# A change to a kernel

A Trainium2 kernel in raw Bass. Each change is traced through the code before it is run; then its result is given, and at the end why.

## The inputs

From the reference program:

~~~python
kernel_name = 'mk_conv_preact_d1_conv_nchw128_r2_94fca1'
~~~

The reference program's inputs, by name, type and shape:

~~~text
x: float32 [4, 64, 128, 128]
L0_conv_w_qkv: float32 [192, 64]
L0_conv_b_qkv: float32 [192]
L0_conv_w_dw: float32 [192, 1, 3, 3]
L0_conv_b_dw: float32 [192]
L0_conv_temperature: float32 [4, 1, 1]
L0_conv_w_mlp: float32 [64, 64]
L0_conv_b_mlp: float32 [64]
L0_conv_w_proj: float32 [64, 64]
L0_conv_b_proj: float32 [64]
~~~

## The kernel

This version passes the check below.

~~~python
from contextlib import ExitStack
import numpy as np
import concourse.bass as bass
from concourse import mybir
ALU = mybir.AluOpType
ACT = mybir.ActivationFunctionType
F32 = mybir.dt.float32
F16 = mybir.dt.float16
AX_X = mybir.AxisListType.X
ABSMAX = bass.bass_isa.ReduceOp.absmax
B, C, H, W = 4, 64, 128, 128
HEADS, WS = 4, 8
HW = WS * WS
QKV = 3 * C
P = 2 * C
PAIRS = B // 2
TAPS = 9
EPS = 1e-5
GROUPS = 4
GW = WS
STRIP = GROUPS * GW
BAND = 2 * WS
STRIPS = W // STRIP
BANDS = H // BAND
STEPS = PAIRS * BANDS * STRIPS
PAIR_STEPS = BANDS * STRIPS
PW = W + 2
PIX = PW * (H + 2)
HR, HC = BAND + 2, STRIP + 2
NP = BAND * GW
PASSES = 14
NPIX = GROUPS * P
WINDOWS = 2 * GROUPS
CHUNKS = BANDS
STAT_ROWS = 512 // W
STATS = H // STAT_ROWS
WSCALE = 1024.0
XSCALE = 64.0
BIAS_ROWS = 32
NEG = -3.0e38
TINY = 1.0e-12
SCALED = 2 * QKV
BIASES = 4 * QKV
def wait(engine, semaphore, value):
    if isinstance(value, int) and value <= 0:
        return
    engine.wait_ge(semaphore, value)
SCALES_SET = 24
MEANS_SET = SCALES_SET + 2
def build(nc, x, w_dw_rows, w_qkv_scale, biases, weights, inside_c, out):
    with ExitStack() as ctx:
        def sb(name, shape, dt=F32):
            return ctx.enter_context(nc.sbuf_tensor(name, shape, dt))
        def psum(name):
            return ctx.enter_context(nc.psum_tensor(name, [P, 512], F32))
        def sem(name):
            return ctx.enter_context(nc.semaphore(name))
        X = sb("X", [P, PAIRS * PIX])
        Xv = X[:].rearrange("p (j r c) -> p j r c", j=PAIRS, c=PW)
        Xr = X[:].rearrange("p (r c) -> p r c", c=PW)
        T = sb("T", [P, HR, HC])
        high_n = sb("high_n", [P, HR, HC], F16)
        low_n = sb("low_n", [P, HR, HC], F16)
        full, part = [P, 2, 2, GROUPS, HR * GW], [P, 2, 2, GROUPS, NP]
        high01 = sb("high01", full, F16)
        high2low0 = sb("high2low0", full, F16)
        high2low1 = sb("high2low1", full, F16)
        low2rows = sb("low2rows", part, F16)
        low2inside = sb("low2inside", part, F16)
        conv_w = sb("conv_w", [P, PASSES, QKV], F16)
        score_scale = sb("score_scale", [P, 1])
        v_scale = sb("v_scale", [P, 1])
        qkv = sb("qkv", [P, 2, GROUPS, 3, 2, C])
        scores = sb("scores", [P, WINDOWS, C])
        probs = scores
        probs_t = sb("probs_t", [P, GROUPS, 2, C])
        v_t = sb("v_t", [P, NPIX])
        gate = sb("gate", [P, NPIX])
        mixed = sb("mixed", [P, BAND, STRIP])
        neg_max = sb("neg_max", [P, WINDOWS])
        total = sb("total", [P, WINDOWS])
        inv_total = sb("inv_total", [P, WINDOWS])
        staged = sb("staged", [P, 2, BAND, W])
        consts = sb("consts", [P, 4 * P + 2 * HW + 3])
        ident, group_mean, mlp, proj = (consts[:, n * P:(n + 1) * P] for n in range(4))
        b_mlp = consts[:, 4 * P:4 * P + HW]
        other_head = consts[:, 4 * P + HW:4 * P + 2 * HW]
        b_proj = consts[:, 4 * P + 2 * HW:4 * P + 2 * HW + 1]
        split = consts[:, 4 * P + 2 * HW + 1:4 * P + 2 * HW + 3]
        inside_rc = sb("inside_rc", [P, H + W], F16)
        in_rows, in_cols = inside_rc[:, 0:H], inside_rc[:, H:H + W]
        stats = sb("stats", [P, STATS, 6])
        mean_var = sb("mean_var", [P, 2])
        small = sb("small", [P, 8])
        norm = sb("norm", [P, 2])
        scratch = staged[:].rearrange("p a b c -> p (a b c)")
        w_dw_b = scratch[:, 0:TAPS * QKV]
        w_full = scratch[:, TAPS * QKV:2 * TAPS * QKV]
        w_t = scratch[:, 2 * TAPS * QKV:2 * TAPS * QKV + QKV]
        temper = scratch[:, 2 * TAPS * QKV + QKV:2 * TAPS * QKV + 2 * QKV]
        w_max = scratch[:, 2 * TAPS * QKV + 2 * QKV:2 * TAPS * QKV + 3 * QKV]
        by_tap = "p (t o) -> p t o"
        high_w = w_dw_b[:, 0:TAPS * QKV // 2].bitcast(F16)
        low_w = w_dw_b[:, TAPS * QKV // 2:TAPS * QKV].bitcast(F16)
        bias = slice(C, C + BIAS_ROWS)
        dw_max, chan = gate[:, 0:QKV], gate[:, QKV:2 * QKV]
        spare = qkv[:, 1].rearrange("p g k t c -> p (g k t c)")
        b_qkv_b, b_dw_b, bias_a, bias_d = (spare[:, n * QKV:(n + 1) * QKV] for n in range(4))
        bias_hi = spare[bias, 4 * QKV:4 * QKV + QKV // 2].bitcast(F16)
        inv_chan = v_t[:, 0:QKV]
        bias_lo, bias_hi_f = v_t[bias, QKV:2 * QKV], scores[bias, 0:3].rearrange("p w c -> p (w c)")
        diagonal = scores[:, 4, :]
        conv_ps = [psum("conv_ps0"), psum("conv_ps1")]
        scores_ps = psum("scores_ps")
        gate_ps = psum("gate_ps")
        v_t_ps = psum("v_t_ps")
        probs_t_ps = psum("probs_t_ps")
        mix_ps = psum("mix_ps")
        proj_ps = psum("proj_ps")
        x_in = [sem(f"x_in{n}") for n in range(CHUNKS)]
        x_in_next = sem("x_in_next")
        weights_in = sem("weights_in")
        consts_in = sem("consts_in")
        w_max_ready = sem("w_max_ready")
        w_tempered = sem("w_tempered")
        w_product = sem("w_product")
        w_scaled = sem("w_scaled")
        w_high_ready = sem("w_high_ready")
        conv_w_ready = sem("conv_w_ready")
        low_w_ready = sem("low_w_ready")
        borders_clear = sem("borders_clear")
        chan_ready = sem("chan_ready")
        biases_used = sem("biases_used")
        setup = sem("setup")
        group_mean_done = sem("group_mean_done")
        centred = sem("centred")
        group_var_done = sem("group_var_done")
        var_ready = sem("var_ready")
        dev_ready = sem("dev_ready")
        norm_chain = sem("norm_chain")
        norm_ready = sem("norm_ready")
        high_ready = sem("high_ready")
        low_ready = sem("low_ready")
        operands_ready = sem("operands_ready")
        inside_ready = sem("inside_ready")
        conv_done = sem("conv_done")
        qkv_ready = sem("qkv_ready")
        gate_done = sem("gate_done")
        v_t_done = sem("v_t_done")
        scores_done = sem("scores_done")
        max_ready = sem("max_ready")
        masked = sem("masked")
        shifted = sem("shifted")
        exp_ready = sem("exp_ready")
        total_ready = sem("total_ready")
        inv_ready = sem("inv_ready")
        probs_ready = sem("probs_ready")
        probs_t_done = sem("probs_t_done")
        probs_t_ready = sem("probs_t_ready")
        v_t_ready = sem("v_t_ready")
        gate_biased = sem("gate_biased")
        gate_ready = sem("gate_ready")
        mix_done = sem("mix_done")
        mixed_ready = sem("mixed_ready")
        proj_done = sem("proj_done")
        out_ready = sem("out_ready")
        staged_free = sem("staged_free")
        stored = staged_free
        def patch(s, r0, c0, rows, cols):
            row = ((s >> 2) & (PAIRS * BANDS - 1)) * BAND + ((s >> 5) & (PAIRS - 1)) * 2
            return Xr[:, bass.ds(row + r0, rows), bass.ds((s & 3) * STRIP + c0, cols)]
        block = ctx.enter_context(nc.Block())
        @block.sync
        def _(sp):
            halves = x.rearrange("(j b) c h w -> j (b c) h w", j=PAIRS)
            rows = H // CHUNKS
            for n in range(CHUNKS):
                sp.dma_start(Xv[:, 0, 1 + n * rows:1 + (n + 1) * rows, 1:1 + W],
                             halves[0, :, n * rows:(n + 1) * rows, :]).then_inc(x_in[n], 16)
            sp.wait_ge(consts_in, 16 * 2)
            for n in range(CHUNKS):
                sp.dma_start(Xv[:, 1, 1 + n * rows:1 + (n + 1) * rows, 1:1 + W],
                             halves[1, :, n * rows:(n + 1) * rows, :]).then_inc(x_in_next, 16)
            bands = out.rearrange("(j b) c h w -> j (b c) h w", j=PAIRS)
            for j in range(PAIRS):
                with sp.Fori(0, BANDS // 2) as i:
                    for k in range(2):
                        sp.wait_ge(out_ready, (i * 2 + (j * BANDS + k + 1)) * STRIPS)
                        sp.wait_ge(stored, (i * 2 + (j * BANDS + k + 2)) * 16)
                        sp.dma_start(bands[j, :, bass.ds((i * 2 + k) * BAND, BAND), :],
                                     staged[:, k]).then_inc(stored, 16)
            sp.wait_ge(stored, 16 * (2 + PAIRS * BANDS))
        @block.gpsimd
        def _(pool):
            nc.gpsimd.memset(Xv[:, :, 0:H + 2:H + 1, :], 0.0)
            nc.gpsimd.memset(Xv[:, :, 1:H + 1, 0:PW:PW - 1], 0.0).then_inc(borders_clear, 1)
            nc.gpsimd.memset(small[:, 6:7], 0.0).then_inc(staged_free, 32)
            pool.wait_ge(weights_in, 16 * 3)
            nc.gpsimd.tensor_tensor(w_t, w_t, temper, ALU.mult).then_inc(w_tempered, 1)
            pool.wait_ge(w_tempered, 1)
            nc.gpsimd.partition_all_reduce(w_max, w_t, P, ABSMAX).then_inc(w_max_ready, 1)
            over = [P, TAPS, QKV]
            wf = w_full.rearrange(by_tap, t=TAPS)
            nc.gpsimd.tensor_tensor(wf, w_dw_b.rearrange(by_tap, t=TAPS), w_t.unsqueeze(1).to_broadcast(over),
                                    ALU.mult).then_inc(w_product, 1)
            pool.wait_ge(w_product, 1)
            pool.wait_ge(chan_ready, 1)
            nc.gpsimd.tensor_tensor(wf, wf, inv_chan.unsqueeze(1).to_broadcast(over), ALU.mult).then_inc(w_scaled, 1)
            pool.wait_ge(biases_used, 1)
            pool.wait_ge(w_scaled, 1)
            pool.wait_ge(consts_in, 16 * 2)
            def inside(s, k):
                wait(pool, conv_done, (s - 1) * GROUPS)
                r = in_rows[bias, bass.ds(((s >> 2) & (BANDS - 1)) * BAND, BAND)]
                c = in_cols[bias, bass.ds((s & (STRIPS - 1)) * STRIP, STRIP)].rearrange("p (g c) -> p g c", c=GW)
                over = [BIAS_ROWS, GROUPS, BAND, GW]
                for t in range(2):
                    last = nc.gpsimd.tensor_tensor(
                        low2inside[bias, k, t].rearrange("p g (r c) -> p g r c", c=GW),
                        r.unsqueeze(1).unsqueeze(3).to_broadcast(over), c.unsqueeze(2).to_broadcast(over), ALU.mult)
                last.then_inc(inside_ready, 1)
            inside(0, 0)
            inside(1, 1)
            with pool.Fori(1, STEPS // 2) as i:
                for k in range(2):
                    inside(i * 2 + k, k)
        @block.scalar
        def _(act):
            act.dma_start(scratch[:, 2 * TAPS * QKV:2 * TAPS * QKV + SCALED], w_qkv_scale).then_inc(weights_in, 16)
            act.dma_start(w_dw_b, w_dw_rows).then_inc(weights_in, 16)
            act.dma_start(spare[:, 0:BIASES], biases).then_inc(weights_in, 16)
            act.dma_start(consts[:], weights).then_inc(consts_in, 16)
            act.dma_start(inside_rc[:], inside_c).then_inc(consts_in, 16)
            def conv_weights():
                act.wait_ge(w_scaled, 1)
                act.wait_ge(chan_ready, 1)
                nc.scalar.activation(high_w, w_full, ACT.Copy).then_inc(w_high_ready, 1)
                act.wait_ge(w_high_ready, 1)
                hw, lw = (w.rearrange("p (y x o) -> p y x o", y=3, x=3) for w in (high_w, low_w))
                up, down = slice(0, C), slice(C, P)
                for first, half, of, col in ((0, up, hw, 0), (0, down, hw, 1), (6, up, hw, 2), (6, down, hw, 0),
                                             (9, down, hw, 1), (3, up, lw, 0), (3, down, lw, 1), (9, up, lw, 2)):
                    if of is lw:
                        act.wait_ge(low_w_ready, 1)
                    nc.scalar.activation(conv_w[half, first:first + 3, :], of[half, :, col, :], ACT.Copy)
                nc.scalar.activation(conv_w[up, 12, :], hw[up, 0, 2, :], ACT.Copy)
                nc.scalar.activation(conv_w[down, 12, :], hw[down, 1, 2, :], ACT.Copy)
                nc.scalar.activation(conv_w[up, 13, :], hw[up, 2, 2, :], ACT.Copy).then_inc(conv_w_ready, 1)
            def deviation(n):
                act.wait_ge(var_ready, n)
                nc.scalar.activation(small[:, 3:4], small[:, 2:3], ACT.Sqrt).then_inc(dev_ready, 1)
            def high(s):
                act.wait_ge(norm_ready, s + 1)
                wait(act, operands_ready, s)
                nc.scalar.activation(high_n[:], T[:], ACT.Copy).then_inc(high_ready, 1)
            def evacuate(s, k, g):
                act.wait_ge(conv_done, s * GROUPS + (g + 1))
                wait(act, v_t_done, s - 1)
                nc.scalar.activation(qkv[:, k, g].rearrange("p k t c -> p t k c"),
                                     conv_ps[g % 2][:, 0:2 * QKV].rearrange("p (t k c) -> p t k c", t=2, k=3),
                                     ACT.Copy).then_inc(qkv_ready, 1)
            def v_up(s):
                act.wait_ge(v_t_done, s)
                wait(act, mix_done, s - 1)
                nc.scalar.activation(v_t[:], v_t_ps[:], ACT.Identity, scale=v_scale[:, 0:1]).then_inc(v_t_ready, 1)
            def exponent(s):
                act.wait_ge(shifted, s)
                nc.scalar.activation(probs[:], scores[:], ACT.Exp, scale=score_scale[:, 0:1]).then_inc(exp_ready, 1)
            def gelu(s):
                act.wait_ge(gate_biased, s)
                nc.scalar.activation(gate[:], gate[:], ACT.Gelu).then_inc(gate_ready, 1)
                nc.scalar.activation(small[:, 7:8], small[:, 6:7], ACT.Exp)
            def probs_up(s):
                act.wait_ge(probs_t_done, s)
                wait(act, mix_done, s - 1)
                nc.scalar.activation(probs_t[:], probs_t_ps[:].rearrange("p (g u c) -> p g u c", g=GROUPS, u=2),
                                     ACT.Copy).then_inc(probs_t_ready, 1)
            def step(s, k, conv=True, prepare=True, attend=True, new_pair=0):
                if conv:
                    evacuate(s, k, 0)
                if attend:
                    exponent(s)
                if conv:
                    evacuate(s, k, 1)
                if attend:
                    v_up(s)
                if conv:
                    evacuate(s, k, 2)
                if attend:
                    probs_up(s)
                if conv:
                    evacuate(s, k, 3)
                if new_pair:
                    deviation(new_pair)
                if prepare:
                    high(s + 2)
                if attend:
                    gelu(s)
            conv_weights()
            deviation(1)
            high(0)
            high(1)
            step(0, 0, attend=False)
            act.wait_ge(setup, SCALES_SET)
            step(1, 1)
            with act.Fori(1, (PAIR_STEPS - 2) // 2) as i:
                for k in range(2):
                    step(i * 2 + k, k)
            step(PAIR_STEPS - 2, 0, new_pair=2)
            step(PAIR_STEPS - 1, 1)
            with act.Fori(PAIR_STEPS // 2, STEPS // 2 - 1) as i:
                for k in range(2):
                    step(i * 2 + k, k)
            step(STEPS - 2, 0, prepare=False)
            step(STEPS - 1, 1, prepare=False)
            step(STEPS, 0, conv=False, prepare=False)
        @block.vector
        def _(dve):
            count = [0]
            def link(ins):
                count[0] += 1
                ins.then_inc(setup, 1)
                dve.wait_ge(setup, count[0])
            def statistics(pair, n):
                rows = Xr[:, bass.ds(n * STAT_ROWS + (pair * (H + 2) + 1), STAT_ROWS), 1:1 + W]
                return nc.vector.bn_stats(stats[:, bass.ds(n, 1), :], rows)
            def normaliser(pair):
                c0 = pair * 7
                dve.wait_ge(borders_clear, 1)
                link(nc.vector.bn_aggr(mean_var[:], stats[:].rearrange("p n k -> p (n k)")))
                dve.wait_ge(group_mean_done, pair + 1)
                if pair:
                    dve.wait_ge(norm_ready, PAIR_STEPS)
                nc.vector.tensor_copy(norm[:, 0:1], proj_ps[:, 0:1]).then_inc(norm_chain, 1)
                dve.wait_ge(norm_chain, c0 + 1)
                nc.vector.tensor_tensor(small[:, 0:1], mean_var[:, 0:1], norm[:, 0:1],
                                        ALU.subtract).then_inc(norm_chain, 1)
                dve.wait_ge(norm_chain, c0 + 2)
                nc.vector.scalar_tensor_tensor(small[:, 1:2], small[:, 0:1], small[:, 0:1], mean_var[:, 1:2],
                                               op0=ALU.mult, op1=ALU.add).then_inc(centred, 1)
                dve.wait_ge(group_var_done, pair + 1)
                nc.vector.tensor_scalar(small[:, 2:3], proj_ps[:, 1:2], EPS, None, ALU.add).then_inc(var_ready, 1)
                dve.wait_ge(dev_ready, pair + 1)
                nc.vector.reciprocal(small[:, 4:5], small[:, 3:4]).then_inc(norm_chain, 1)
                dve.wait_ge(norm_chain, c0 + 3)
                nc.vector.scalar_tensor_tensor(small[:, 5:6], small[:, 4:5], small[:, 4:5], small[:, 2:3],
                                               op0=ALU.mult, op1=ALU.mult).then_inc(norm_chain, 1)
                dve.wait_ge(norm_chain, c0 + 4)
                nc.vector.tensor_scalar(small[:, 5:6], small[:, 5:6], -0.5 * XSCALE, 1.5 * XSCALE,
                                        ALU.mult, ALU.add).then_inc(norm_chain, 1)
                dve.wait_ge(norm_chain, c0 + 5)
                nc.vector.tensor_tensor(norm[:, 1:2], small[:, 4:5], small[:, 5:6], ALU.mult).then_inc(norm_chain, 1)
                for edge in (Xv[:, pair, 0:H + 2:H + 1, :], Xv[:, pair, 1:H + 1, 0:PW:PW - 1]):
                    last = nc.vector.tensor_scalar(edge, edge, norm[:, 0:1], None, ALU.add)
                last.then_inc(norm_chain, 1)
                dve.wait_ge(norm_chain, c0 + 7)
            def normalise(s):
                wait(dve, high_ready, s)
                wait(dve, operands_ready, s)
                nc.vector.tensor_scalar(T[:], patch(s, 0, 0, HR, HC), norm[:, 0:1], norm[:, 1:2],
                                        ALU.subtract, ALU.mult).then_inc(norm_ready, 1)
            def low(s):
                dve.wait_ge(high_ready, s + 1)
                nc.vector.tensor_tensor(low_n[:], T[:], high_n[:], ALU.subtract).then_inc(low_ready, 1)
            def operands(s, k, t):
                dve.wait_ge(low_ready, s + 1)
                wait(dve, conv_done, (s - 1) * GROUPS)
                upper, lower = slice(0, C), slice(C, P)
                image = slice(t * C, t * C + C)
                for to, half, of, col, row in (
                        (high01, upper, high_n, 0, 0), (high01, lower, high_n, 1, 0),
                        (high2low0, upper, high_n, 2, 0), (high2low0, lower, low_n, 0, 0),
                        (high2low1, upper, high_n, 2, 0), (high2low1, lower, low_n, 1, 0),
                        (low2rows, upper, low_n, 2, 0), (low2rows, lower, low_n, 2, 1),
                        (low2inside, upper, low_n, 2, 2)):
                    to = to[half, k, t].rearrange("p g (r c) -> p g r c", c=GW)
                    of = of[image, row:row + to.shape[2], col:col + STRIP]
                    last = nc.vector.tensor_copy(to, of.rearrange("p r (g c) -> p g r c", c=GW))
                if t == 1:
                    last.then_inc(operands_ready, 1)
            def mix(s):
                dve.wait_ge(mix_done, s - 1)
                dve.wait_ge(gate_ready, s - 1)
                wait(dve, proj_done, s - 2)
                nc.vector.tensor_tensor(
                    mixed[:].rearrange("p r (g c) -> p g r c", g=GROUPS),
                    mix_ps[:].rearrange("p (g r c) -> p g r c", g=GROUPS, c=GW),
                    gate[:].rearrange("p (g r c) -> p g r c", g=GROUPS, c=GW), ALU.mult).then_inc(mixed_ready, 1)
            def scores_up(s):
                dve.wait_ge(scores_done, s)
                wait(dve, probs_t_done, s - 1)
                over = [P, WINDOWS, C]
                nc.vector.tensor_tensor(scores[:], scores_ps[:].rearrange("p (w c) -> p w c", c=C),
                                        other_head.unsqueeze(1).to_broadcast(over), ALU.add).then_inc(masked, 1)
                dve.wait_ge(masked, s)
                nc.vector.tensor_reduce(neg_max[:], scores[:], AX_X, ALU.max, negate=True).then_inc(max_ready, 1)
                dve.wait_ge(max_ready, s)
                nc.vector.tensor_tensor(scores[:], scores[:], neg_max[:].unsqueeze(2).to_broadcast(over),
                                        ALU.add).then_inc(shifted, 1)
            def gate_up(s):
                dve.wait_ge(gate_done, s)
                wait(dve, mixed_ready, s - 1)
                nc.vector.scalar_tensor_tensor(
                    gate[:].rearrange("p (w y) -> p w y", y=HW), gate_ps[:].rearrange("p (w y) -> p w y", y=HW),
                    v_scale[:, 0:1], b_mlp.unsqueeze(1).to_broadcast([P, WINDOWS, HW]), op0=ALU.mult,
                    op1=ALU.add).then_inc(gate_biased, 1)
            def divide(s):
                dve.wait_ge(exp_ready, s)
                nc.vector.tensor_reduce(total[:], probs[:], AX_X, ALU.add).then_inc(total_ready, 1)
                dve.wait_ge(total_ready, s)
                nc.vector.reciprocal(inv_total[:], total[:]).then_inc(inv_ready, 1)
                dve.wait_ge(inv_ready, s)
                nc.vector.tensor_tensor(probs[:], probs[:],
                                        inv_total[:].unsqueeze(2).to_broadcast([P, WINDOWS, C]),
                                        ALU.mult).then_inc(probs_ready, 1)
            def residual(s):
                r = s - 2
                dve.wait_ge(proj_done, s - 1)
                dve.wait_ge(staged_free, ((r >> 2) + 1) * 16)
                to = staged[:].rearrange("p a r w -> p (a r) w")
                to = to[:, bass.ds(((r >> 2) & 1) * BAND, BAND), bass.ds((r & 3) * STRIP, STRIP)]
                nc.vector.scalar_tensor_tensor(to, proj_ps[:].rearrange("p (r c) -> p r c", c=STRIP), b_proj,
                                               patch(r, 1, 1, BAND, STRIP), op0=ALU.add,
                                               op1=ALU.add).then_inc(out_ready, 1)
            def step(s, k, prepare=True, attend=True, finish=True, ahead=True, more=()):
                if prepare:
                    low(s + 1)
                    operands(s + 1, 1 - k, 0)
                if finish:
                    mix(s)
                if attend:
                    scores_up(s)
                    gate_up(s)
                    divide(s)
                if prepare:
                    operands(s + 1, 1 - k, 1)
                for pair, n in more:
                    statistics(pair, n)
                if ahead:
                    normalise(s + 2)
                if finish:
                    residual(s)
            def scales():
                link(nc.vector.tensor_reduce(dw_max, w_dw_b.rearrange("p (t o) -> p o t", t=TAPS), AX_X, ALU.max,
                                             apply_absolute_value=True))
                for b in (b_qkv_b, b_dw_b):
                    link(nc.vector.tensor_tensor(b, b, temper, ALU.mult))
                for b in (b_qkv_b, b_dw_b):
                    link(nc.vector.scalar_tensor_tensor(b, b, -1.0, b, op0=ALU.mult, op1=ALU.max))
                dve.wait_ge(w_max_ready, 1)
                link(nc.vector.tensor_tensor(chan, w_max, b_qkv_b, ALU.max))
                link(nc.vector.tensor_tensor(chan, chan, dw_max, ALU.mult))
                link(nc.vector.tensor_tensor(chan, chan, b_dw_b, ALU.max))
                link(nc.vector.tensor_scalar(chan, chan, TINY, None, ALU.max))
                link(nc.vector.tensor_reduce(small[:, 5:6], chan[:, C:2 * C], AX_X, ALU.max))
                link(nc.vector.tensor_scalar(chan[:, C:2 * C], chan[:, C:2 * C], 0.0, small[:, 5:6], ALU.mult, ALU.add))
                link(nc.vector.reciprocal(inv_chan, chan))
                dve.wait_ge(w_product, 1)
                nc.vector.tensor_scalar(inv_chan, inv_chan, WSCALE, None, ALU.mult).then_inc(chan_ready, 1)
            def scale_columns():
                for part, column in ((0, score_scale), (2, v_scale)):
                    for half in (slice(0, C), slice(C, P)):
                        last = nc.vector.tensor_tensor(diagonal[half], chan[half, part * C:(part + 1) * C],
                                                       ident[half, half], ALU.mult)
                    link(last)
                    link(nc.vector.tensor_reduce(column[:], diagonal, AX_X, ALU.add))
                unscale = 1.0 / (WSCALE * XSCALE)
                link(nc.vector.tensor_scalar(v_scale[:], v_scale[:], unscale, None, ALU.mult))
                link(nc.vector.tensor_scalar(score_scale[:], score_scale[:], unscale * unscale, chan[:, C:C + 1],
                                             ALU.mult, ALU.mult))
            def bias_weights():
                dve.wait_ge(chan_ready, 1)
                a = bias_a[bias]
                link(nc.vector.tensor_tensor(a, a, bias_d[bias], ALU.mult))
                link(nc.vector.tensor_tensor(a, a, temper[bias], ALU.mult))
                link(nc.vector.tensor_tensor(a, a, inv_chan[bias], ALU.mult))
                link(nc.vector.tensor_copy(bias_hi, a))
                link(nc.vector.tensor_tensor(bias_lo, a, bias_hi, ALU.subtract))
                link(nc.vector.tensor_scalar(bias_hi_f, bias_hi, split[bias, 0:1], None, ALU.mult))
                nc.vector.scalar_tensor_tensor(conv_w[bias, 13, :], bias_lo, split[bias, 1:2], bias_hi_f,
                                               op0=ALU.mult, op1=ALU.add).then_inc(biases_used, 1)
                dve.wait_ge(biases_used, 1)
            def low_weights():
                dve.wait_ge(w_high_ready, 1)
                nc.vector.tensor_tensor(low_w, w_full, high_w, ALU.subtract).then_inc(low_w_ready, 1)
                dve.wait_ge(low_w_ready, 1)
            each = STATS // CHUNKS
            for n in range(CHUNKS):
                dve.wait_ge(x_in[n], 16)
                for m in range(each):
                    last = statistics(0, n * each + m)
                if n == 1:
                    dve.wait_ge(weights_in, 16 * 3)
                    scales()
                if n == 3:
                    dve.wait_ge(consts_in, 16 * 2)
                    bias_weights()
                    scale_columns()
                if n == 6:
                    low_weights()
            link(last)
            assert count[0] == SCALES_SET + 1, count
            normaliser(0)
            assert count[0] == MEANS_SET, count
            normalise(0)
            low(0)
            operands(0, 0, 0)
            operands(0, 0, 1)
            normalise(1)
            step(0, 0, attend=False, finish=False)
            step(1, 1, finish=False)
            stat_from = PAIR_STEPS - 2 - STATS // 2
            with dve.Fori(1, stat_from // 2) as i:
                for k in range(2):
                    step(i * 2 + k, k)
            dve.wait_ge(x_in_next, 16 * CHUNKS)
            with dve.Fori(stat_from // 2, (PAIR_STEPS - 2) // 2) as i:
                for k in range(2):
                    step(i * 2 + k, k, more=[(1, i * 4 + (2 * k + m - 2 * stat_from)) for m in range(2)])
            step(PAIR_STEPS - 2, 0, ahead=False)
            normaliser(1)
            normalise(PAIR_STEPS)
            step(PAIR_STEPS - 1, 1)
            with dve.Fori(PAIR_STEPS // 2, STEPS // 2 - 1) as i:
                for k in range(2):
                    step(i * 2 + k, k)
            step(STEPS - 2, 0, ahead=False)
            step(STEPS - 1, 1, prepare=False, ahead=False)
            step(STEPS, 0, prepare=False, ahead=False)
            step(STEPS + 1, 1, prepare=False, attend=False, ahead=False)
        @block.tensor
        def _(pe):
            def group_stats(n):
                pe.wait_ge(setup, MEANS_SET + n - 1)
                wait(pe, out_ready, 0 if n == 1 else PAIR_STEPS - 3)
                nc.tensor.matmul(proj_ps[:, 0:1], group_mean, mean_var[:, 0:1], start=True,
                                 stop=True).then_inc(group_mean_done, 1)
                pe.wait_ge(centred, n)
                nc.tensor.matmul(proj_ps[:, 1:2], group_mean, small[:, 1:2], start=True,
                                 stop=True).then_inc(group_var_done, 1)
            def conv(s, k, g):
                if g == 0:
                    pe.wait_ge(operands_ready, s + 1)
                    pe.wait_ge(inside_ready, s + 1)
                wait(pe, qkv_ready, s * GROUPS + (g - 1))
                for t in range(2):
                    def rows(tensor, y=0, p=P):
                        return tensor[0:p, k, t, g, y * GW:y * GW + NP]
                    passes = [rows(high01, y) for y in range(3)] * 2
                    passes += [rows(high2low0, y) for y in range(3)] + [rows(high2low1, y) for y in range(3)]
                    passes += [rows(low2rows), rows(low2inside, p=C + BIAS_ROWS)]
                    for n, pixels in enumerate(passes):
                        last = nc.tensor.matmul(conv_ps[g % 2][:, t * QKV:(t + 1) * QKV], pixels,
                                                conv_w[0:pixels.shape[0], n, :],
                                                start=(n == 0), stop=(n == len(passes) - 1))
                last.then_inc(conv_done, 1)
            def attend(s, k):
                pe.wait_ge(qkv_ready, s * GROUPS)
                wait(pe, masked, s - 1)
                wait(pe, gate_biased, s - 1)
                for g in range(GROUPS):
                    v = qkv[:, k, g, 2].rearrange("p t c -> p (t c)")
                    last = nc.tensor.matmul(gate_ps[:, g * P:(g + 1) * P], v, mlp, start=True, stop=True)
                last.then_inc(gate_done, 1)
                for g in range(GROUPS):
                    for t in range(2):
                        for u in range(2):
                            h = slice(u * HW, (u + 1) * HW)
                            last = nc.tensor.matmul(
                                scores_ps[u * C:(u + 1) * C, (2 * g + t) * C:(2 * g + t + 1) * C],
                                qkv[h, k, g, 0, t, :], qkv[h, k, g, 1, t, :], start=True, stop=True)
                last.then_inc(scores_done, 1)
                wait(pe, v_t_ready, s - 1)
                for g in range(GROUPS):
                    v = qkv[:, k, g, 2].rearrange("p t c -> p (t c)")
                    last = nc.tensor.transpose(v_t_ps[:, g * P:(g + 1) * P], v, ident)
                last.then_inc(v_t_done, 1)
            def turn_probs(s):
                pe.wait_ge(probs_ready, s)
                wait(pe, probs_t_ready, s - 1)
                for g in range(GROUPS):
                    last = nc.tensor.transpose(probs_t_ps[:, g * P:(g + 1) * P],
                                               probs[:, 2 * g:2 * g + 2, :].rearrange("p t c -> p (t c)"), ident)
                last.then_inc(probs_t_done, 1)
            def wait_for_probs(s):
                pe.wait_ge(probs_t_ready, s)
                pe.wait_ge(v_t_ready, s)
                wait(pe, mixed_ready, s - 1)
            def apply_probs(s):
                for g in range(GROUPS):
                    for u in range(2):
                        at = slice(g * P + u * HW, g * P + (u + 1) * HW)
                        for t in range(2):
                            h = slice(t * C, (t + 1) * C)
                            last = nc.tensor.matmul(mix_ps[h, at], probs_t[h, g, u, :], v_t[h, at],
                                                    start=True, stop=True)
                last.then_inc(mix_done, 1)
            def project(s):
                pe.wait_ge(mixed_ready, s - 1)
                wait(pe, out_ready, s - 2)
                nc.tensor.matmul(proj_ps[:], proj, mixed[:].rearrange("p r c -> p (r c)"), start=True,
                                 stop=True).then_inc(proj_done, 1)
            def step(s, k, convolve=True, attention=True, finish=True):
                if convolve:
                    conv(s, k, 0)
                if attention:
                    attend(s, 1 - k)
                if convolve:
                    conv(s, k, 1)
                if convolve:
                    conv(s, k, 2)
                if attention:
                    turn_probs(s)
                if convolve:
                    conv(s, k, 3)
                if attention:
                    wait_for_probs(s)
                if finish:
                    project(s)
                if attention:
                    apply_probs(s)
            pe.wait_ge(consts_in, 16 * 2)
            group_stats(1)
            pe.wait_ge(conv_w_ready, 1)
            pe.wait_ge(biases_used, 1)
            step(0, 0, attention=False, finish=False)
            step(1, 1, finish=False)
            with pe.Fori(1, (PAIR_STEPS - 2) // 2) as i:
                for k in range(2):
                    step(i * 2 + k, k)
            step(PAIR_STEPS - 2, 0)
            group_stats(2)
            step(PAIR_STEPS - 1, 1)
            with pe.Fori(PAIR_STEPS // 2, STEPS // 2) as i:
                for k in range(2):
                    step(i * 2 + k, k)
            step(STEPS, 0, convolve=False)
            step(STEPS + 1, 1, convolve=False, attention=False)
_ORDER = ("x", "w_dw_rows", "w_qkv_scale", "biases", "weights", "inside")
def _inside():
    tap = np.arange(16)
    dy, dx = tap // 3 - 1, tap % 3 - 1
    dy[TAPS:], dx[TAPS:] = 0, 0
    at = np.arange(H)
    rows = ((at + dy[:, None] >= 0) & (at + dy[:, None] < H)) * XSCALE
    cols = ((at + dx[:, None] >= 0) & (at + dx[:, None] < W)) * 1.0
    rows[TAPS + 1:] = 0
    return np.tile(np.concatenate([rows, cols], 1), (P // 16, 1)).astype(np.float16)
def _other_head():
    head = np.arange(P) % C // (C // HEADS)
    return np.where(head[:, None] == head[None, :C], 0.0, NEG).astype(np.float32)
def kernel(x, L0_conv_w_qkv, L0_conv_b_qkv, L0_conv_w_dw, L0_conv_b_dw, L0_conv_temperature, L0_conv_w_mlp,
           L0_conv_b_mlp, L0_conv_w_proj, L0_conv_b_proj):
    import concourse.bacc as _bacc
    from concourse.bass_utils import run_bass_kernel_spmd as _run
    def two(a):
        z = np.zeros_like(a)
        return np.concatenate([np.concatenate([a, z], 1), np.concatenate([z, a], 1)], 0)
    def everywhere(row):
        return np.broadcast_to(row, (P, row.size))
    w_qkv, w_dw = np.asarray(L0_conv_w_qkv), np.asarray(L0_conv_w_dw).reshape(QKV, TAPS)
    b_qkv, b_dw = np.asarray(L0_conv_b_qkv), np.asarray(L0_conv_b_dw)
    f = w_qkv.dtype
    one, none = np.ones(QKV, f), np.zeros((16 - TAPS - 1, QKV), f)
    bias_a = np.concatenate([np.broadcast_to(b_qkv, (TAPS, QKV)), b_dw[None], none] * (P // 16))
    bias_d = np.concatenate([w_dw.T, one[None], none] * (P // 16))
    per_head = np.repeat(np.asarray(L0_conv_temperature).reshape(HEADS), C // HEADS)
    temper = np.concatenate([per_head, one[:2 * C]])
    chan = np.arange(P)
    group = (0.5 * (chan[:, None] // 2 == chan[None, :] // 2)).astype(f)
    arrays = {
        "x": np.asarray(x),
        "w_dw_rows": everywhere(np.ascontiguousarray(w_dw.T).reshape(-1)),
        "w_qkv_scale": np.concatenate([np.concatenate([w_qkv.T] * 2), everywhere(temper)], 1),
        "biases": np.concatenate([everywhere(b_qkv), everywhere(b_dw), bias_a, bias_d], 1),
        "weights": np.concatenate([
            np.eye(P, dtype=f), group, two(np.asarray(L0_conv_w_mlp).T), two(np.asarray(L0_conv_w_proj).T),
            everywhere(np.asarray(L0_conv_b_mlp)), _other_head(), np.concatenate([np.asarray(L0_conv_b_proj)] * 2).reshape(P, 1),
            np.tile(np.repeat(np.eye(2, dtype=f), 16, axis=0), (P // 32, 1))], 1),
        "inside": _inside(),
    }
    nc = _bacc.Bacc("TRN2", target_bir_lowering=False, num_devices=1)
    given, args = {}, []
    for name in _ORDER:
        a = np.ascontiguousarray(arrays[name])
        given[f"in_{name}"] = a
        args.append(nc.dram_tensor(f"in_{name}", a.shape, mybir.dt.from_np(a.dtype), kind="ExternalInput").ap())
    args.append(nc.dram_tensor("out_y", (B, C, H, W), F32, kind="ExternalOutput").ap())
    build(nc, *args)
    return _run(nc, [given], core_ids=[0]).results[0]["out_y"]
~~~

## The check

Each version is built for the chip and then run in the instruction-level simulator with its race detector on. The run must end, and the outputs must be finite and agree with the reference within bounds. A version can fail by a data race, a semaphore race, a deadlock, NaN or inf, wrong values, a read of memory that it has not written, or a refusal by the build. The simulator fills memory that was never written with NaN and refuses most reads of bytes that still belong to an earlier tile.

## Change 1, to the kernel above

~~~diff
--- before.py
+++ after.py
@@ -45,8 +45,9 @@
     if isinstance(value, int) and value <= 0:
         return
     engine.wait_ge(semaphore, value)
-SCALES_SET = 24
-MEANS_SET = SCALES_SET + 2
+NORM_LINKS = 7
+MEANS_SET = 20
+SCALES_SET = MEANS_SET + 6
 def build(nc, x, w_dw_rows, w_qkv_scale, biases, weights, inside_c, out):
     with ExitStack() as ctx:
         def sb(name, shape, dt=F32):
@@ -172,12 +173,13 @@
         block = ctx.enter_context(nc.Block())
         @block.sync
         def _(sp):
+            sp.dma_start(w_dw_b, w_dw_rows).then_inc(weights_in, 16)
+            sp.dma_start(spare[:, 0:BIASES], biases).then_inc(weights_in, 16)
             halves = x.rearrange("(j b) c h w -> j (b c) h w", j=PAIRS)
             rows = H // CHUNKS
             for n in range(CHUNKS):
                 sp.dma_start(Xv[:, 0, 1 + n * rows:1 + (n + 1) * rows, 1:1 + W],
                              halves[0, :, n * rows:(n + 1) * rows, :]).then_inc(x_in[n], 16)
-            sp.wait_ge(consts_in, 16 * 2)
             for n in range(CHUNKS):
                 sp.dma_start(Xv[:, 1, 1 + n * rows:1 + (n + 1) * rows, 1:1 + W],
                              halves[1, :, n * rows:(n + 1) * rows, :]).then_inc(x_in_next, 16)
@@ -206,8 +208,11 @@
             pool.wait_ge(w_product, 1)
             pool.wait_ge(chan_ready, 1)
             nc.gpsimd.tensor_tensor(wf, wf, inv_chan.unsqueeze(1).to_broadcast(over), ALU.mult).then_inc(w_scaled, 1)
+            pool.wait_ge(w_scaled, 1)
+            pool.wait_ge(w_high_ready, 1)
+            nc.gpsimd.tensor_tensor(low_w, w_full, high_w, ALU.subtract).then_inc(low_w_ready, 1)
+            pool.wait_ge(low_w_ready, 1)
             pool.wait_ge(biases_used, 1)
-            pool.wait_ge(w_scaled, 1)
             pool.wait_ge(consts_in, 16 * 2)
             def inside(s, k):
                 wait(pool, conv_done, (s - 1) * GROUPS)
@@ -227,8 +232,6 @@
         @block.scalar
         def _(act):
             act.dma_start(scratch[:, 2 * TAPS * QKV:2 * TAPS * QKV + SCALED], w_qkv_scale).then_inc(weights_in, 16)
-            act.dma_start(w_dw_b, w_dw_rows).then_inc(weights_in, 16)
-            act.dma_start(spare[:, 0:BIASES], biases).then_inc(weights_in, 16)
             act.dma_start(consts[:], weights).then_inc(consts_in, 16)
             act.dma_start(inside_rc[:], inside_c).then_inc(consts_in, 16)
             def conv_weights():
@@ -251,7 +254,7 @@
                 nc.scalar.activation(small[:, 3:4], small[:, 2:3], ACT.Sqrt).then_inc(dev_ready, 1)
             def high(s):
                 act.wait_ge(norm_ready, s + 1)
-                wait(act, operands_ready, s)
+                wait(act, operands_ready, s * 2)
                 nc.scalar.activation(high_n[:], T[:], ACT.Copy).then_inc(high_ready, 1)
             def evacuate(s, k, g):
                 act.wait_ge(conv_done, s * GROUPS + (g + 1))
@@ -324,39 +327,41 @@
             def statistics(pair, n):
                 rows = Xr[:, bass.ds(n * STAT_ROWS + (pair * (H + 2) + 1), STAT_ROWS), 1:1 + W]
                 return nc.vector.bn_stats(stats[:, bass.ds(n, 1), :], rows)
-            def normaliser(pair):
-                c0 = pair * 7
-                dve.wait_ge(borders_clear, 1)
-                link(nc.vector.bn_aggr(mean_var[:], stats[:].rearrange("p n k -> p (n k)")))
-                dve.wait_ge(group_mean_done, pair + 1)
+            def means(pair):
                 if pair:
                     dve.wait_ge(norm_ready, PAIR_STEPS)
+                link(nc.vector.bn_aggr(mean_var[:], stats[:].rearrange("p n k -> p (n k)")))
+            def centre(pair):
+                dve.wait_ge(group_mean_done, pair + 1)
                 nc.vector.tensor_copy(norm[:, 0:1], proj_ps[:, 0:1]).then_inc(norm_chain, 1)
-                dve.wait_ge(norm_chain, c0 + 1)
+                dve.wait_ge(norm_chain, pair * NORM_LINKS + 1)
                 nc.vector.tensor_tensor(small[:, 0:1], mean_var[:, 0:1], norm[:, 0:1],
                                         ALU.subtract).then_inc(norm_chain, 1)
-                dve.wait_ge(norm_chain, c0 + 2)
+                dve.wait_ge(norm_chain, pair * NORM_LINKS + 2)
                 nc.vector.scalar_tensor_tensor(small[:, 1:2], small[:, 0:1], small[:, 0:1], mean_var[:, 1:2],
                                                op0=ALU.mult, op1=ALU.add).then_inc(centred, 1)
+            def variance(pair):
                 dve.wait_ge(group_var_done, pair + 1)
                 nc.vector.tensor_scalar(small[:, 2:3], proj_ps[:, 1:2], EPS, None, ALU.add).then_inc(var_ready, 1)
+            def normaliser(pair):
                 dve.wait_ge(dev_ready, pair + 1)
                 nc.vector.reciprocal(small[:, 4:5], small[:, 3:4]).then_inc(norm_chain, 1)
-                dve.wait_ge(norm_chain, c0 + 3)
+                dve.wait_ge(norm_chain, pair * NORM_LINKS + 3)
                 nc.vector.scalar_tensor_tensor(small[:, 5:6], small[:, 4:5], small[:, 4:5], small[:, 2:3],
                                                op0=ALU.mult, op1=ALU.mult).then_inc(norm_chain, 1)
-                dve.wait_ge(norm_chain, c0 + 4)
+                dve.wait_ge(norm_chain, pair * NORM_LINKS + 4)
                 nc.vector.tensor_scalar(small[:, 5:6], small[:, 5:6], -0.5 * XSCALE, 1.5 * XSCALE,
                                         ALU.mult, ALU.add).then_inc(norm_chain, 1)
-                dve.wait_ge(norm_chain, c0 + 5)
+                dve.wait_ge(norm_chain, pair * NORM_LINKS + 5)
                 nc.vector.tensor_tensor(norm[:, 1:2], small[:, 4:5], small[:, 5:6], ALU.mult).then_inc(norm_chain, 1)
+                dve.wait_ge(borders_clear, 1)
                 for edge in (Xv[:, pair, 0:H + 2:H + 1, :], Xv[:, pair, 1:H + 1, 0:PW:PW - 1]):
                     last = nc.vector.tensor_scalar(edge, edge, norm[:, 0:1], None, ALU.add)
                 last.then_inc(norm_chain, 1)
-                dve.wait_ge(norm_chain, c0 + 7)
+                dve.wait_ge(norm_chain, (pair + 1) * NORM_LINKS)
             def normalise(s):
                 wait(dve, high_ready, s)
-                wait(dve, operands_ready, s)
+                wait(dve, operands_ready, s * 2)
                 nc.vector.tensor_scalar(T[:], patch(s, 0, 0, HR, HC), norm[:, 0:1], norm[:, 1:2],
                                         ALU.subtract, ALU.mult).then_inc(norm_ready, 1)
             def low(s):
@@ -376,8 +381,7 @@
                     to = to[half, k, t].rearrange("p g (r c) -> p g r c", c=GW)
                     of = of[image, row:row + to.shape[2], col:col + STRIP]
                     last = nc.vector.tensor_copy(to, of.rearrange("p r (g c) -> p g r c", c=GW))
-                if t == 1:
-                    last.then_inc(operands_ready, 1)
+                last.then_inc(operands_ready, 1)
             def mix(s):
                 dve.wait_ge(mix_done, s - 1)
                 dve.wait_ge(gate_ready, s - 1)
@@ -422,7 +426,9 @@
                 nc.vector.scalar_tensor_tensor(to, proj_ps[:].rearrange("p (r c) -> p r c", c=STRIP), b_proj,
                                                patch(r, 1, 1, BAND, STRIP), op0=ALU.add,
                                                op1=ALU.add).then_inc(out_ready, 1)
-            def step(s, k, prepare=True, attend=True, finish=True, ahead=True, more=()):
+            def step(s, k, prepare=True, attend=True, finish=True, ahead=True, more=(), new_pair=0):
+                if new_pair:
+                    means(new_pair)
                 if prepare:
                     low(s + 1)
                     operands(s + 1, 1 - k, 0)
@@ -432,8 +438,13 @@
                     scores_up(s)
                     gate_up(s)
                     divide(s)
+                if new_pair:
+                    centre(new_pair)
                 if prepare:
                     operands(s + 1, 1 - k, 1)
+                if new_pair:
+                    variance(new_pair)
+                    normaliser(new_pair)
                 for pair, n in more:
                     statistics(pair, n)
                 if ahead:
@@ -441,6 +452,7 @@
                 if finish:
                     residual(s)
             def scales():
+                dve.wait_ge(weights_in, 16 * 3)
                 link(nc.vector.tensor_reduce(dw_max, w_dw_b.rearrange("p (t o) -> p o t", t=TAPS), AX_X, ALU.max,
                                              apply_absolute_value=True))
                 for b in (b_qkv_b, b_dw_b):
@@ -470,6 +482,7 @@
                                              ALU.mult, ALU.mult))
             def bias_weights():
                 dve.wait_ge(chan_ready, 1)
+                dve.wait_ge(consts_in, 16 * 2)
                 a = bias_a[bias]
                 link(nc.vector.tensor_tensor(a, a, bias_d[bias], ALU.mult))
                 link(nc.vector.tensor_tensor(a, a, temper[bias], ALU.mult))
@@ -480,33 +493,26 @@
                 nc.vector.scalar_tensor_tensor(conv_w[bias, 13, :], bias_lo, split[bias, 1:2], bias_hi_f,
                                                op0=ALU.mult, op1=ALU.add).then_inc(biases_used, 1)
                 dve.wait_ge(biases_used, 1)
-            def low_weights():
-                dve.wait_ge(w_high_ready, 1)
-                nc.vector.tensor_tensor(low_w, w_full, high_w, ALU.subtract).then_inc(low_w_ready, 1)
-                dve.wait_ge(low_w_ready, 1)
+            scales()
+            bias_weights()
             each = STATS // CHUNKS
             for n in range(CHUNKS):
                 dve.wait_ge(x_in[n], 16)
                 for m in range(each):
                     last = statistics(0, n * each + m)
-                if n == 1:
-                    dve.wait_ge(weights_in, 16 * 3)
-                    scales()
-                if n == 3:
-                    dve.wait_ge(consts_in, 16 * 2)
-                    bias_weights()
-                    scale_columns()
-                if n == 6:
-                    low_weights()
             link(last)
-            assert count[0] == SCALES_SET + 1, count
+            means(0)
+            assert count[0] == MEANS_SET, count
+            centre(0)
+            variance(0)
             normaliser(0)
-            assert count[0] == MEANS_SET, count
             normalise(0)
             low(0)
             operands(0, 0, 0)
             operands(0, 0, 1)
             normalise(1)
+            scale_columns()
+            assert count[0] == SCALES_SET, count
             step(0, 0, attend=False, finish=False)
             step(1, 1, finish=False)
             stat_from = PAIR_STEPS - 2 - STATS // 2
@@ -517,9 +523,7 @@
             with dve.Fori(stat_from // 2, (PAIR_STEPS - 2) // 2) as i:
                 for k in range(2):
                     step(i * 2 + k, k, more=[(1, i * 4 + (2 * k + m - 2 * stat_from)) for m in range(2)])
-            step(PAIR_STEPS - 2, 0, ahead=False)
-            normaliser(1)
-            normalise(PAIR_STEPS)
+            step(PAIR_STEPS - 2, 0, new_pair=1)
             step(PAIR_STEPS - 1, 1)
             with dve.Fori(PAIR_STEPS // 2, STEPS // 2 - 1) as i:
                 for k in range(2):
@@ -530,20 +534,22 @@
             step(STEPS + 1, 1, prepare=False, attend=False, ahead=False)
         @block.tensor
         def _(pe):
-            def group_stats(n):
-                pe.wait_ge(setup, MEANS_SET + n - 1)
-                wait(pe, out_ready, 0 if n == 1 else PAIR_STEPS - 3)
+            def group_mean_of(pair):
+                pe.wait_ge(setup, MEANS_SET if pair == 0 else SCALES_SET + 1)
+                wait(pe, out_ready, 0 if pair == 0 else PAIR_STEPS - 4)
                 nc.tensor.matmul(proj_ps[:, 0:1], group_mean, mean_var[:, 0:1], start=True,
                                  stop=True).then_inc(group_mean_done, 1)
-                pe.wait_ge(centred, n)
+            def group_var_of(pair):
+                pe.wait_ge(centred, pair + 1)
                 nc.tensor.matmul(proj_ps[:, 1:2], group_mean, small[:, 1:2], start=True,
                                  stop=True).then_inc(group_var_done, 1)
             def conv(s, k, g):
                 if g == 0:
-                    pe.wait_ge(operands_ready, s + 1)
                     pe.wait_ge(inside_ready, s + 1)
                 wait(pe, qkv_ready, s * GROUPS + (g - 1))
                 for t in range(2):
+                    if g == 0:
+                        pe.wait_ge(operands_ready, s * 2 + (t + 1))
                     def rows(tensor, y=0, p=P):
                         return tensor[0:p, k, t, g, y * GW:y * GW + NP]
                     passes = [rows(high01, y) for y in range(3)] * 2
@@ -600,19 +606,23 @@
                 wait(pe, out_ready, s - 2)
                 nc.tensor.matmul(proj_ps[:], proj, mixed[:].rearrange("p r c -> p (r c)"), start=True,
                                  stop=True).then_inc(proj_done, 1)
-            def step(s, k, convolve=True, attention=True, finish=True):
+            def step(s, k, convolve=True, attention=True, finish=True, new_pair=0):
                 if convolve:
                     conv(s, k, 0)
                 if attention:
                     attend(s, 1 - k)
                 if convolve:
                     conv(s, k, 1)
-                if convolve:
                     conv(s, k, 2)
+                if new_pair:
+                    group_mean_of(new_pair)
                 if attention:
                     turn_probs(s)
                 if convolve:
                     conv(s, k, 3)
+                if new_pair:
+                    group_var_of(new_pair)
+                    pe.wait_ge(var_ready, new_pair + 1)
                 if attention:
                     wait_for_probs(s)
                 if finish:
@@ -620,7 +630,8 @@
                 if attention:
                     apply_probs(s)
             pe.wait_ge(consts_in, 16 * 2)
-            group_stats(1)
+            group_mean_of(0)
+            group_var_of(0)
             pe.wait_ge(conv_w_ready, 1)
             pe.wait_ge(biases_used, 1)
             step(0, 0, attention=False, finish=False)
@@ -628,8 +639,7 @@
             with pe.Fori(1, (PAIR_STEPS - 2) // 2) as i:
                 for k in range(2):
                     step(i * 2 + k, k)
-            step(PAIR_STEPS - 2, 0)
-            group_stats(2)
+            step(PAIR_STEPS - 2, 0, new_pair=1)
             step(PAIR_STEPS - 1, 1)
             with pe.Fori(PAIR_STEPS // 2, STEPS // 2) as i:
                 for k in range(2):
~~~

### Trace

1. The hunks in order.
- Constants: `NORM_LINKS = 7`, `MEANS_SET = 20`, `SCALES_SET = 26`.
- SP: two weight DMAs move to its head, and the `consts_in` wait before the pair 1 loads goes.
- Pool: gains the `low_w` subtract (`w_high_ready`, `low_w_ready`).
- ACT: loses two DMAs; `high` waits `operands_ready` at `s * 2`.
- DVE: `normaliser` splits into `means`, `centre`, `variance`, `normaliser`, and the `borders_clear` wait moves down. `normalise` waits `s * 2`, and `operands` increments once per image.
- DVE `step`: gains `new_pair`. `scales` and `bias_weights` run before the statistics; `scale_columns` runs after `normalise(1)`.
- PE: group statistics split and move inside step 30; `conv` waits per image.

2. Setup counts. `scales()` links 1 + 2 + 2 (5), then four on `chan` (9), then reduce, scalar and reciprocal (12). `bias_weights()` adds 6 (18). `link(last)` gives 19 and `means(0)` gives 20, equal to `MEANS_SET`. `scale_columns()` adds four in the loop and two after it: 26, equal to `SCALES_SET`. `means(1)` makes 27, which PE awaits as `SCALES_SET + 1`. Only DVE increments `setup`, and each link waits on its own value. Both asserts hold.

3. Weight DMAs. Three DMAs add 48 to `weights_in`, now from two queues. The Trainium skill says that issuing engines give no completion order and that an intermediate count shows nothing. The readers wait for `16 * 3`, the full total, in `scales()` and on Pool. No partial value is used, so the split is harmless.

4. Pair 1 loads issued early. They write `Xv[:, 1, 1..128, 1:129]`; the Pool memsets write rows 0 and 129 and columns 0 and 129. The bytes are disjoint. The first reader, `statistics(1, 0)`, follows `dve.wait_ge(x_in_next, 16 * CHUNKS)`, the full sum of eight DMAs.

5. Can Pool's `low_w` write overrun a reader of `w_dw_b`? `low_w` is the second half of `w_dw_b`. DVE's `dw_max` read precedes `chan_ready`, which Pool awaited; Pool's own product is behind `w_product`. `w_full` is final after `w_scaled`, and `high_w` after `w_high_ready`. All operands are SBUF, 1728 elements per partition, with no PSUM, so GpSimd can reach them. ACT sends `w_high_ready` without needing `low_w_ready` first, so there is no cycle. `biases_used` needs only DVE, `chan_ready` and `consts_in`. The later overwrite of `staged` by `residual` follows `low_w_ready`, `conv_w_ready` and `proj_done`.

6. Is scratch still alive for the late `scale_columns`? It reads `chan` in `gate`, whose next writer is `gate_up(1)`, later on DVE. It writes `scores[:, 4]`, first reused by `scores_up(1)`. ACT's first uses of the scale columns, and its overwrite of `v_t` and `qkv[:, 1]`, come in its step 1, after `act.wait_ge(setup, SCALES_SET)`. The evacuations of ACT step 0 write only `qkv[:, 0]`. DVE's last waits before `scale_columns`, in `normalise(1)`, need only `high_ready` 1 and `operands_ready` 2. The aliases close at the setup wait.

7. `operands_ready` doubled. After `operands(s, k, 1)` the value is 2s+2.
- Step 0: `high(1)` and `normalise(1)` wait 2, the two images of step 0. `normalise(2)` waits 4, supplied by `operands(1, 1, *)` in DVE step 0.
- PE `conv(0,0,0)` waits 1 before image 0 and 2 before image 1.
- Middle, s=14: 29 and 30.
- Last, s=63: 127 and 128, and DVE step 62 brings the total to 128.

Overwrites keep `conv_done` at `(s - 1) * GROUPS`, which covers `conv(s-2)` on the same slot. All increments come from DVE, and each is on the last copy of the in-order queue. Image 1's `start` clears bits of a bank whose image 0 group is already complete, so nothing accumulates wrongly.

8. Pair 0 normaliser. `norm_chain` is 1 (copy), 2 (subtract), 3 (reciprocal), 4, 5, 6, then 7 at the second edge. The waits are 1, 2, 3, 4, 5, 7. `borders_clear` precedes the edge additions and `normalise(0)` follows 7, so no reader sees an unwritten border. Pair 1 gives 8 to 14 with the same shape.

9. `means(1)` at the head of DVE step 30. `STATS` = 32 and `stat_from` = 14, so steps 14 to 29 write indices 0 to 31. Is the last `bn_stats` finished before `bn_aggr`? Step 29 issues statistics 30 and 31, then `normalise(31)`, which makes `norm_ready` 32. `dve.wait_ge(norm_ready, PAIR_STEPS)` waits for that later instruction; the Trainium skill gives DVE a strict FIFO, so the earlier statistics are complete. The same wait proves that `normalise(31)`, the last user of the old `norm`, is done before `centre(1)` rewrites it. `mean_var`'s old readers ended before `group_mean_done` 1 and `centred` 1.

10. `proj_ps` in step 30. `project(29)` is `proj_done` 28, and `residual(29)` reads it and makes `out_ready` 28. PE awaits `PAIR_STEPS - 4` = 28 before the mean matmul, so there is no bank overlap. `centre` reads column 0 and only afterwards raises `centred` to 2, which precedes the variance matmul. DVE then reads column 1 and sets `var_ready` to 2, which PE awaits before `project(30)`. That one needs `out_ready` 28, already met. Every write and read of the bank alternates behind a semaphore.

11. Deadlock test for step 30. PE: conv 0, `attend`, conv 1, conv 2, mean, `turn_probs`, conv 3, variance, `var_ready`. DVE: `means`, low, image 0, mix, scores, gate, divide, `centre`, image 1, `variance`. ACT: evacuate 0, exponent, evacuate 1, `v_up`, evacuate 2, `probs_up`, evacuate 3, deviation.
- Conv 2 needs `qkv_ready` 121, evacuation 0, which waits on nothing later.
- `divide` needs `exp_ready` 30, supplied after `shifted` 30.
- `turn_probs` needs `probs_ready` 30, from before `centre`.
- Conv 3 needs 122, which follows the exponent.
- `variance` needs PE past conv 3; image 1 of step 31 needs `conv_done` 120, already there.
- ACT deviation needs `var_ready` 2 and evacuation 3, both available.
- `normalise(32)` needs `high_ready` 32 (from ACT step 29) and `operands_ready` 64 (from image 1 of step 31).
- ACT `high(32)` then gets `norm_ready` 33, and `residual(30)` gets `proj_done` 29.

The chain advances without a cycle.

12. Step 31 onwards: `project(31)` waits `out_ready` 29 from `residual(30)`. The normal cadence resumes and the tail steps are unaltered.

13. No fault was met. The riskiest new access is the mean matmul into `proj_ps` inside step 30, with a residual and a projection on either side. It is closed by `wait(pe, out_ready, 0 if pair == 0 else PAIR_STEPS - 4)` before it and `pe.wait_ge(var_ready, new_pair + 1)` after it. The arithmetic is the same apart from the engine of one subtraction. The forecast is a pass.

Verdict before the run: it passes the check (chance of passing: 91 in 100).

### Result

The version passed the check.

## Why change 1 passed

A near version failed with a data race:

~~~text
RaceCondition: Single-core race (core 0)
READ(stats) without proper synchronization with prior op WRITE(stats) which is DVE instruction #980, but this READ is only synchronized with DVE instructions through #979.
Prior Instruction I-1332 : DVE BNStats out=[dt.float32@stats_set:R[DVE_tmp_1351][[192, 128], [1, 6]]] in=[dt.float32@X_set:R[DVE_tmp_1345][[33800, 128], [130, 4], [1, 128]]] 
Current Instruction I-1456 : DVE BNStatsAggregate out=[dt.float32@mean_var_set:[[2, 128], [1, 2]]] in=[dt.float32@stats_set:[[192, 128], [1, 192]]]  update:S[setup]++1
~~~

From that version to this one:

~~~diff
--- before.py
+++ after.py
@@ -329,9 +329,9 @@
                 return nc.vector.bn_stats(stats[:, bass.ds(n, 1), :], rows)
             def means(pair):
+                if pair:
+                    dve.wait_ge(norm_ready, PAIR_STEPS)
                 link(nc.vector.bn_aggr(mean_var[:], stats[:].rearrange("p n k -> p (n k)")))
             def centre(pair):
                 dve.wait_ge(group_mean_done, pair + 1)
-                if pair:
-                    dve.wait_ge(norm_ready, PAIR_STEPS)
                 nc.vector.tensor_copy(norm[:, 0:1], proj_ps[:, 0:1]).then_inc(norm_chain, 1)
                 dve.wait_ge(norm_chain, pair * NORM_LINKS + 1)
~~~

The weak place is `means(1)`, moved to the head of DVE step 30. It reads all of `stats`, and the `bn_stats` calls of step 29 (indices 30 and 31) increment nothing. In the old kernel `normaliser(1)` ran after `step(PAIR_STEPS - 2, ...)`. The `low` there waited for `high_ready` 32, which ACT gives only after `norm_ready` 32, and `normalise(31)` follows those statistics on DVE. The move loses that cover.

`dve.wait_ge(norm_ready, PAIR_STEPS)` before the `bn_aggr` restores it. The near version had this wait only in `centre`, after the read. Its message names the pair: BNStats, DVE #980, writes `stats`, and BNStatsAggregate reads it while synchronized only through #979. Likely #979 is the last copy of `operands(30, 0, 1)`, awaited by `normalise(31)` as `operands_ready` 62, and #980 is the statistic of index 30. The deciding rule comes from the message: the checker wants a write and a later read of the same bytes synchronized, by a wait or an explicit drain, even between two DVE instructions. The Trainium skill also says that the DRAIN does not make such a read safe, though it reports that one intervening op removed the staleness. Here `normalise(31)` and `residual(29)` intervene, so harm on a chip is unclear (not run).

The trace in hindsight. Step 9 decided it: it asked whether the last `bn_stats` is finished before `bn_aggr` and closed it with the `norm_ready` wait of 32, the line the near version lacks at that place. Recounted: `stat_from` 14, indices 0 to 31 over steps 14 to 29, `setup` 20, 26 and 27, `operands_ready` 128, `qkv_ready` 121 and 122, `out_ready` 28. Step 13 ranks the `proj_ps` matmul as riskiest; the near run shows a failure at step 9's read instead. The pass settles, for the checker, the deadlock chain of step 11 and the scratch aliases of steps 5 and 6.

To carry over. When a reader is moved earlier in an engine's own stream, find which semaphore wait used to cover its unsignalled same-engine writers, and check that an equivalent wait still stands before the read, not merely before a later write.
